# A change to a kernel

A Trainium2 kernel in raw Bass. Each change is traced through the code before it is run; then its result is given, and at the end why.

## The inputs

From the reference program:

~~~python
kernel_name = 'mk_decoder_preln_d1_seqx_r4_6592c0'
~~~

The reference program's inputs, by name, type and shape:

~~~text
x: float32 [32, 100, 256]
ctx_1024: float32 [32, 361, 256]
mask_Bx1x1xS2_if1: int32 [32, 1, 1, 361]
L0_attn_wq: float32 [1024, 256]
L0_attn_wk: float32 [1024, 256]
L0_attn_wv: float32 [1024, 256]
L0_attn_wo: float32 [256, 1024]
L0_xattn_Wq: float32 [256, 256]
L0_xattn_bq: float32 [256]
L0_xattn_Wk: float32 [256, 256]
L0_xattn_bk: float32 [256]
L0_xattn_Wv: float32 [256, 256]
L0_xattn_bv: float32 [256]
L0_xattn_Wo: float32 [256, 256]
L0_xattn_bo: float32 [256]
L0_ffn_centroids: float32 [8, 256]
L0_ffn_w1: float32 [8, 256, 1024]
L0_ffn_b1: float32 [8, 1024]
L0_ffn_w2: float32 [8, 1024, 256]
L0_ffn_b2: float32 [8, 256]
L0_ffn_gamma: float32 [8, 256]
L0_ffn_beta: float32 [8, 256]
~~~

## The kernel

This version passes the check below. Parts that the changes do not touch are left out, as marked.

~~~python
from contextlib import ExitStack
import concourse.bass as bass
from concourse import mybir
F32 = mybir.dt.float32
F32R = mybir.dt.float32r
I32 = mybir.dt.int32
U32 = mybir.dt.uint32
ALU = mybir.AluOpType
ACT = mybir.ActivationFunctionType
AX_X = mybir.AxisListType.X
B, S, D = 32, 100, 256
KD = D // 128
EPS = 1e-5
H1, HD1 = 16, 64
O1 = H1 * HD1
QUAD = 4
QUADS = B // QUAD
QT_TOK = QUAD * S
GH = 4
GB = H1 // GH
GQ = QUAD * GB
ROWS = S * O1 // HD1
NT = O1 // 128
# ... lines 24 to 32 left out
T = 256
# ... lines 34 to 41 left out
def constants(nc, c):
    with nc.semaphore("pool_step") as pool_step, nc.Block() as block:
        @block.gpsimd
        def _(pool):
# ... lines 46 to 68 left out
        def _(dve):
# ... lines 70 to 73 left out
def reach(eng, semaphore, value):
    if isinstance(value, int) and value <= 0:
        return
    eng.wait_ge(semaphore, value)
def at_batch(tensor, b, cols):
    if isinstance(b, int):
        return tensor[:, b, cols]
    return tensor[:, bass.ds(b, 1), cols].rearrange("p b d -> p (b d)")
def stage_for_cross_attention(c, ctx, nc):
    at = [0]
    def take(words):
        at[0] += words
        return c.stage[:, at[0] - words:at[0]]
    def weight():
        return take(KD * D).rearrange("p (k n) -> p k n", k=KD)
    c.wk_st, c.wv_st, c.wq_sb, c.wo_sb = weight(), weight(), weight(), weight()
    c.bq_sb, c.bk_sb, c.bv_sb = take(KD), take(KD), take(KD)
    c.bo_sb = take(D)[0:S]
    c.mask_t, c.key_dead, c.key_live = (take(3 * B)[0:KT[0]].rearrange("p (k b) -> p k b", k=3) for _ in range(3))
    c.mask_t = c.mask_t.bitcast(I32)
    c.mask_b = take(S2E)[0:B].bitcast(I32)
    c.bias_b = take(S2E)[0:B].bitcast(F32R)
    c.first_context = take(KD * S2).rearrange("p (k s) -> p k s", k=KD)
    for name in ("w2_loaded", "mask_cleared", "mask_t_loaded", "mask_b_loaded", "key_mask_ready", "bias_ready",
                 "bias_stored", "ctx_loaded", "q_cleared", "ones_stored"):
        c.cross[name] = ctx.enter_context(nc.semaphore(name + "_x"))
def self_attention(nc, c, x, wqkT, wvT, woT, v_dram, xs, cross):
    with ExitStack() as ctx:
        def sb(name, shape, dt=F32):
            return ctx.enter_context(nc.sbuf_tensor(name, shape, dt))
        def psum(name, shape, dt=F32):
            return ctx.enter_context(nc.psum_tensor(name, shape, dt))
        def sem(name):
            return ctx.enter_context(nc.semaphore(name))
        PAD = 256 - 2 * S
        w_stage = c.stage[:].rearrange("p (i k n) -> p i k n", i=2, k=KD)
        w_hi = sb("w_hi", [128, 4, KD, O1], F32R)
        w_lo = sb("w_lo", [128, 4, KD, O1], F32R)
# ... lines 112 to 118 left out
        q_t = sb("q_t", [128, 2, ROWS])
        k_t = sb("k_t", [128, 2, ROWS])
        v_tok = sb("v_tok", [S, 2, O1])
        v_ext = sb("v_ext", [S, QUAD, H1, HD1 + 1])
        q_hi = sb("q_hi1", [128, 2, GH * S], F32R)
        k_pair = sb("k_pair", [128, 2, GH * 2 * S + PAD], F32R)
        row_max = sb("row_max", [S, 2, 2, GH])
        diag = sb("diag", [S, 2, GH, S], F32R)
# ... lines 127 to 142 stand in the diff
        w_loaded = [sem(f"w_loaded{i}") for i in range(4)]
        w_hi_ready = sem("w_hi_ready")
        w_lo_ready = sem("w_lo_ready")
        vo_hi_ready = sem("vo_hi_ready")
        vo_lo_ready = sem("vo_lo_ready")
# ... lines 148 to 163 left out
        max_ready = sem("max_ready")
        diag_ready = sem("diag_ready")
        shifted_ready = sem("shifted_ready")
        probs_ready = sem("probs_ready")
        pv_ready = sem("pv_ready")
        recip_ready = sem("recip_ready")
# ... lines 170 to 176 stand in the diff
        FILLS = FV + 2 * QUAD
        EARLY = FQ + 10
        ORDER = [*range(EARLY), *range(FV, FV + 4), *range(EARLY, FV), *range(FV + 4, FILLS)]
# ... lines 180 to 185 left out
        def pair_keys(copy, r, a):
            rows = slice(64 * a, 64 * a + 64)
            out = k_pair[rows, r % 2, 0:GH * 2 * S].rearrange("p (h g j) -> p h g j", h=GH, g=2)[:, :, a, :]
            src = k_t[rows, r // GB, GH * S * (r % GB):GH * S * (r % GB + 1)]
# ... lines 190 to 194 left out
        ROUNDS = GQ // 2
        AHEAD = {ROUNDS + 1: (FQ, FQ + 1), ROUNDS + 2: (FQ + 2, FQ + 3)}
        TAIL = 3
        def batch_of(g):
            return 2 * (g // (2 * GB)) + g % 2
        def quarter_of(g):
            return g % (2 * GB) // 2
        def in_round(r):
            return (2 * r, 2 * r + 1) if 0 <= r < ROUNDS else ()
        def last_round_of_pair(r):
            return 0 <= r < ROUNDS and r % GB == GB - 1
        def spread(copy, f, a):
            t, dst = (f - FQ) // 2, (q_t if (f - FQ) % 2 == 0 else k_t)
            src = bank(f)[64 * a:64 * a + 64, 0:QT_TOK].rearrange("p (i s) -> p i s", s=S)
            for odd in range(2):
# ... lines 210 to 221 stand in the diff
            def load_x(q, landed):
                sp.dma_start(c.x[:, QUAD * q:QUAD * (q + 1), 0:D],
                             x[QUAD * q:QUAD * (q + 1)].rearrange("b s d -> s b d")).then_inc(landed, 16)
            load_x(0, x_first)
            sp.wait_ge(w_loaded[0], 16)
            load_x(1, x_second)
            for i, w in ((2, wvT), (3, woT)):
                sp.wait_ge(w_lo_ready, i - 1)
                sp.dma_start(w_stage[:, i % 2].rearrange("p k n -> p (k n)").rearrange(
                    "p (k n) -> p k n", n=w.shape[1]), w.rearrange("(k p) n -> p k n", p=128)
                             ).then_inc(w_loaded[i], 16)
            for q in range(2, QUADS):
                load_x(q, x_loaded)
            sp.wait_ge(x_loaded, 16 * (QUADS - 2))
            sp.dma_start(xs.rearrange("(k p) d -> p k d", p=128),
                         c.empty[:].unsqueeze(1).to_broadcast([128, SLOTS // 128, ROWW])).then_inc(c.xs_cleared, 16)
            def values_through(q):
                for pair in (0, 2):
                    for i in (pair, pair + 1):
                        b = q * QUAD + i
                        rows = v_dram[b] if isinstance(b, int) else v_dram[bass.ds(b, 1)].rearrange(
# ... lines 243 to 246 left out
                    for i in (pair, pair + 1):
                        b = q * QUAD + i
                        flat = v_dram[b].rearrange("s n -> (s n)") if isinstance(b, int) else (
                            v_dram[bass.ds(b, 1)].rearrange("b s n -> (b s n)"))
                        sp.wait_ge(v_stored[i], q * 16 + 16)
                        sp.dma_start(v_ext[:, i, :, 0:HD1], flat.rearrange("(h j d) -> j h d", j=S, d=HD1)
                                     ).then_inc(v_loaded[i], 16)
            def cross_inputs():
                sp.wait_ge(vo_lo_ready, 2)
                for dst, src in ((c.wk_st, cross["wk"]), (c.wv_st, cross["wv"]), (c.wq_sb, cross["wq"]),
                                 (c.wo_sb, cross["wo"])):
                    sp.dma_start(dst, src.rearrange("(k p) n -> p k n", p=128)).then_inc(c.cross["w2_loaded"], 16)
                for dst, src in ((c.bq_sb, cross["bq"]), (c.bk_sb, cross["bk"]), (c.bv_sb, cross["bv"]),
                                 (c.bo_sb, cross["bo"].rearrange("(o n) -> o n", o=1).to_broadcast([S, D]))):
                    sp.dma_start(dst, src).then_inc(c.cross["w2_loaded"], 16)
                sp.dma_start(c.first_context, cross["ctxT"][0].rearrange("(k p) s -> p k s", p=128)
                             ).then_inc(c.cross["ctx_loaded"], 16)
                sp.dma_start(cross["qd"].rearrange("p t r g s -> (p t r g s)").rearrange("(r n s) -> r n s", n=16, s=S),
                             c.empty[:, 0:S].unsqueeze(1).to_broadcast([128, 16, S])).then_inc(c.cross["q_cleared"], 16)
                sp.dma_start(cross["ones"], c.ones_f[:]).then_inc(c.cross["ones_stored"], 16)
                sp.wait_ge(c.cross["mask_cleared"], 2)
                for kt in range(3):
                    sp.dma_start(c.mask_t[0:KT[kt], kt, :], cross["maskT"][KT0[kt]:KT0[kt] + KT[kt], :]
                                 ).then_inc(c.cross["mask_t_loaded"], 16)
                sp.dma_start(c.mask_b[:, 0:S2], cross["mask"]).then_inc(c.cross["mask_b_loaded"], 16)
            values_through(0)
            cross_inputs()
            with sp.Fori(1, QUADS) as q:
                values_through(q)
            sp.wait_ge(c.cross["bias_ready"], 1)
            sp.dma_start(cross["kb"], c.bias_b.bitcast(F32)).then_inc(c.cross["bias_stored"], 16)
            sp.wait_ge(c.cross["bias_stored"], 16)
            sp.wait_ge(c.cross["ones_stored"], 16)
            sp.wait_ge(c.cross["q_cleared"], 16)
        @block.scalar
        def _(act):
            for i, w in enumerate((wqkT[:, 0:O1], wqkT[:, O1:2 * O1])):
                act.dma_start(w_stage[:, i], w.rearrange("(k p) n -> p k n", p=128)).then_inc(w_loaded[i], 16)
            for i in range(2):
                act.wait_ge(w_loaded[i], 16)
                act.copy(w_hi[:, i], w_stage[:, i]).then_inc(w_hi_ready, 1)
            def leading_bits(q):
                for k in range(KD):
                    act.wait_ge(filled, q * FILLS + (k + 1))
                    act.copy(x_hi[:, k], bank(k)[:, 0:QT_TOK]).then_inc(drained_act, 1)
            def heads_out(q, f):
                act.wait_ge(filled, q * FILLS + (PLACE[f] + 1))
                spread(act.copy, f, 0).then_inc(drained_act, 1)
            def values_out(q, f):
# ... lines 296 to 301 left out
                act.copy(v_tok[0:64, i % 2, 512 * v:512 * (v + 1)], bank(f)[0:64, :]).then_inc(drained_act, 1)
            def round_operands(q, r):
                if r >= 2:
                    act.wait_ge(scores_ready, q * GQ + 2 * (r - 1))
                pair_keys(act.copy, r, 0).then_inc(k_pair_act, 1)
                act.copy(q_hi[:, r % 2], q_t[:, r // GB, GH * S * (r % GB):GH * S * (r % GB + 1)]
                         ).then_inc(q_hi_ready, 1)
            def quad(q, last):
                for f in body_fills():
                    if f < FV:
                        heads_out(q, f)
                    else:
                        values_out(q, f)
                act.wait_ge(drained_act, q * FILLS + ROUNDS_FROM)
                act.wait_ge(drained_dve, q * FILLS + ROUNDS_FROM)
                if isinstance(q, int) and q == 0:
                    act.wait_ge(pairs_cleared, 1)
                round_operands(q, 0)
                for r in range(-1, ROUNDS + TAIL):
                    for f in values_in(r):
                        values_out(q, f)
                    if r == ROUNDS and not last:
                        leading_bits(q + 1)
                    for f in AHEAD.get(r, ()):
                        if not last:
                            heads_out(q + 1, f)
                    for g in in_round(r - 1):
                        act.wait_ge(shifted_ready, q * GQ + (g + 1))
                        if g >= 2:
                            act.wait_ge(pv_ready, q * GQ + (g - 1))
                        act.activation(probs[:, g % 2], ps_t[g % 2][0:S, 0:GH * S], ACT.Exp,
# ... lines 333 to 344 stand in the diff
            for f in range(FQ, FQ + 4):
                heads_out(0, f)
            quad(0, False)
            with act.Fori(1, QUADS - 1) as q:
                quad(q, False)
            quad(QUADS - 1, True)
        @block.gpsimd
        def _(pool):
            pool.memset(v_ext[:, :, :, HD1:HD1 + 1], 1.0).then_inc(ones_ready, 1)
            pool.memset(k_pair[:].bitcast(F32), 0.0).then_inc(pairs_cleared, 1)
            def inverse_root(q):
                pool.wait_ge(mv_ready, q * QUAD + QUAD)
                pool.sem_inc(pool_passed, 1)
# ... lines 358 to 360 left out
            def split_weights(n):
                pool.wait_ge(w_loaded[n + 2], 16)
                pool.tensor_copy(w_hi[:, n + 2], w_stage[:, n]).then_inc(vo_hi_ready, 1)
                pool.wait_ge(vo_hi_ready, n + 1)
                pool.tensor_tensor(w_lo[:, n + 2], w_stage[:, n], w_hi[:, n + 2].bitcast(F32),
                                   ALU.subtract).then_inc(vo_lo_ready, 1)
# ... lines 367 to 369 left out
            pool.wait_ge(vo_lo_ready, 2)
            pool.memset(c.mask_t, 0).then_inc(c.cross["mask_cleared"], 1)
            pool.memset(c.mask_b, 1).then_inc(c.cross["mask_cleared"], 1)
            def cross_masks():
                ready = c.cross["key_mask_ready"]
                pool.wait_ge(c.cross["mask_b_loaded"], 16)
                pool.tensor_scalar(c.bias_b, c.mask_b, 0.0, NEG, ALU.is_equal, ALU.mult
                                   ).then_inc(c.cross["bias_ready"], 1)
                pool.wait_ge(c.cross["mask_t_loaded"], 48)
                pool.tensor_scalar(c.key_dead, c.mask_t, 0.0, None, ALU.is_equal).then_inc(ready, 1)
# ... lines 380 to 397 stand in the diff
        @block.vector
        def _(dve):
            def add_stats(q, i):
                dve.bn_stats(stats[:, i], at_batch(c.x, q * QUAD + i, slice(0, D))).then_inc(stats_ready, 1)
            def moments(q):
                dve.wait_ge(stats_ready, q * QUAD + QUAD)
                dve.sem_inc(dve_passed, 1)
                for i in range(QUAD):
                    dve.bn_aggr(mv[:, i], stats[:, i]).then_inc(mv_ready, 1)
            def low_bits(i):
                dve.wait_ge(w_hi_ready, i + 1)
                dve.tensor_tensor(w_lo[:, i], w_stage[:, i % 2], w_hi[:, i].bitcast(F32),
                                  ALU.subtract).then_inc(w_lo_ready, 1)
# ... lines 411 to 415 left out
            def normalize(q, i):
                dve.wait_ge(rstd_ready, q + 1)
                dve.tensor_scalar(xn[:, i], at_batch(c.x, q * QUAD + i, slice(0, D)), mv[:, i, 0:1],
                                  rstd[:, i:i + 1], ALU.subtract, ALU.mult).then_inc(xn_ready, 1)
# ... lines 420 to 422 left out
            def trailing_bits(q):
                for k in range(KD):
                    dve.wait_ge(drained_act, q * FILLS + (k + 1))
                    dve.tensor_tensor(x_lo[:, k], bank(k)[:, 0:QT_TOK], x_hi[:, k].bitcast(F32),
                                      ALU.subtract).then_inc(drained_dve, 1)
# ... lines 428 to 439 left out
            def quad(q, last):
                for f in body_fills():
# ... lines 442 to 446 left out
                    if n == 0 and not last:
                        if not isinstance(q, int):
                            dve.wait_ge(x_loaded, 16 * (QUADS - 2))
# ... lines 450 to 459 left out
                if isinstance(q, int) and q == 0:
                    dve.wait_ge(pairs_cleared, 1)
                pair_keys(dve.tensor_copy, 0, 1).then_inc(k_pair_dve, 1)
                for r in range(-1, ROUNDS + TAIL):
                    for n, g in enumerate(in_round(r)):
                        dve.wait_ge(scores_ready, q * GQ + (g + 1))
                        if r >= 2:
                            dve.wait_ge(diag_ready, q * GQ + 2 * (r - 1))
# ... lines 468 to 481 stand in the diff
                        dve.wait_ge(pv_ready, q * GQ + (g + 1))
                        o = ps_o[g % 2][0:S, 0:GH * (HD1 + 1)].rearrange("p (h d) -> p h d", h=GH)
                        dve.reciprocal(recip[:, g % 2], o[:, :, HD1]).then_inc(recip_ready, 1)
                        dve.wait_ge(recip_ready, q * GQ + (g + 1))
                        if g >= 2:
                            dve.wait_ge(ot_ready, q * GQ + (g - 1))
                        dve.tensor_tensor(o_norm[:, g % 2].rearrange("p (h d) -> p h d", h=GH), o[:, :, 0:HD1],
                                          recip[:, g % 2].unsqueeze(2).to_broadcast([S, GH, HD1]),
                                          ALU.mult).then_inc(o_ready, 1)
                    if r == ROUNDS and not last:
# ... lines 492 to 495 left out
                    for g in in_round(r - 3):
                        if last_round_of_pair(r - 3):
                            i = batch_of(g)
                            dve.wait_ge(y_ready, q * QUAD + (i - i % 2 + 2))
                            xb = at_batch(c.x, q * QUAD + i, slice(0, D))
                            dve.tensor_tensor(xb, ps_y[i // 2][0:S, D * (i % 2):D * (i % 2 + 1)], xb,
                                              ALU.add).then_inc(x1_ready, 1)
# ... lines 503 to 512 left out
        def _(pe):
# ... lines 514 to 533 left out
            def quad(q, last):
# ... lines 535 to 545 left out
                def head(src, g, h):
                    i = batch_of(g)
                    lo, r = 64 * (i % 2), (quarter_of(g) * GH + h) * S
# ... lines 549 to 554 left out
                for r in range(-1, ROUNDS + TAIL):
# ... lines 556 to 576 left out
                    for g in in_round(r - 2):
# ... lines 578 to 580 left out
                        pe.wait_ge(probs_ready, q * GQ + (g + 1))
                        if g >= 2:
                            pe.wait_ge(o_ready, q * GQ + (g - 1))
# ... lines 584 to 588 left out
                    if r == ROUNDS and not last:
                        pe.wait_ge(max_ready, q * GQ + GQ)
                        turn_x(q + 1)
                    if r == ROUNDS + 1 and not last:
                        pe.wait_ge(probs_ready, q * GQ + GQ)
                        for f in AHEAD[r]:
                            heads_in(q + 1, f)
                    if r == ROUNDS + 2 and not last:
                        pe.wait_ge(x1_ready, q * QUAD + 2)
                        pe.wait_ge(o_ready, q * GQ + GQ)
                        for f in AHEAD[r]:
                            heads_in(q + 1, f)
                    pair = in_round(r - 1)
                    if pair and r >= 2:
                        pe.wait_ge(probs_ready, q * GQ + 2 * (r - 1))
                    for h in range(GH):
                        for g in pair:
                            pe.matmul(ps_t[g % 2][0:S, S * h:S * (h + 1)], head(k_t, g, h), head(q_t, g, h),
                                      start=(h == 0), stop=False, skip_group_check=True)
                    for g in pair:
                        pe.wait_ge(diag_ready, q * GQ + (g + 1))
                        pe.matmul(ps_t[g % 2][0:S, 0:GH * S], c.ones_r[0:S, 0:S],
                                  diag[:, g % 2].rearrange("p h j -> p (h j)"), start=False, stop=True,
                                  skip_group_check=True).then_inc(shifted_ready, 1)
# ... lines 613 to 624 stand in the diff
                                ins = split3(pe, ps_y[i // 2][0:S, D * (i % 2):D * (i % 2 + 1)], hi[:, t, :],
                                             lo[:, t, :], wo_hi[:, t, :], wo_lo[:, t, :], t == 0, t == NT - 1)
                            ins.then_inc(y_ready, 1)
                    for g in in_round(r - 2):
                        pe.wait_ge(o_ready, q * GQ + (g + 1))
# ... lines 630 to 636 stand in the diff
                        ins.then_inc(ot_ready, 1)
            turn_x(0)
            pe.wait_ge(w_lo_ready, 2)
            for f in range(FQ, FQ + 4):
                heads_in(0, f)
            quad(0, False)
            with pe.Fori(1, QUADS - 1) as q:
                quad(q, False)
            quad(QUADS - 1, True)
def row(b):
    return b if isinstance(b, int) else bass.ds(b, 1)
def cross_attention(nc, c, ctxT, kb_dram, kd, qd, ones_dram):
    with ExitStack() as ctx:
        def sb(name, shape, dt=F32):
            return ctx.enter_context(nc.sbuf_tensor(name, shape, dt))
        def psum(name, shape, dt=F32):
            return ctx.enter_context(nc.psum_tensor(name, shape, dt))
        def sem(name):
            return ctx.enter_context(nc.semaphore(name))
        KP = KT[0]
        wq_sb, wk_st, wv_st, wo_sb = c.wq_sb, c.wk_st, c.wv_st, c.wo_sb
        bq_sb, bk_sb, bv_sb, bo_sb, key_live = c.bq_sb, c.bk_sb, c.bv_sb, c.bo_sb, c.key_live
# ... lines 659 to 676 left out
        row_max = sb("row_max2", [S, 2, H2])
# ... lines 678 to 681 left out
        o_norm = sb("o_norm2", [S, D])
        o_t = sb("o_t2", [128, KD * S])
        ps_p = [psum(f"psb_p{i}", [128, 512]) for i in range(2)]
        ps_s = [psum(f"psb_s{i}", [128, 512]) for i in range(2)]
# ... lines 686 to 694 stand in the diff
        ones_placed = sem("ones_placed")
        pad_ready = sem("pad_ready")
        ctx_loaded = [c.cross["ctx_loaded"], sem("ctx_loaded1")]
        c_hi_ready = sem("c_hi_ready")
# ... lines 699 to 723 left out
        max_ready = sem("max2_ready")
        shifted_ready = sem("shifted2_ready")
# ... lines 726 to 730 left out
        o_ready = sem("o2_ready")
        ot_ready = sem("ot2_ready")
        ot_copied = sem("ot2_copied")
        y_ready = sem("y2_ready")
# ... lines 735 to 759 left out
        def bank_free(pe, b, f):
# ... lines 761 to 767 left out
            if not isinstance(b, int) or b >= -3:
                emptied(pe, b, f)
        def more(b, ahead):
            return not isinstance(b, int) or b + ahead < B
        block = ctx.enter_context(nc.Block())
        @block.sync
        def _(sp):
            def ones(n):
                return ones_dram.rearrange("r n -> (r n)")[0:n].rearrange("(o n) -> o n", o=1)
            def context(b, p):
                reach(sp, c_lo_ready, b - 1)
                src = ctxT[row(b)].rearrange("o (k p) s -> p (o k) s", p=128) if not isinstance(b, int) else (
                    ctxT[b].rearrange("(k p) s -> p k s", p=128))
                sp.dma_start(c_t[p], src).then_inc(ctx_loaded[p], 16)
            context(1, 1)
            sp.dma_start(q2[96:97].rearrange("p b u g s -> p (b u g s)").bitcast(F32),
                         ones(16 * 2 * S)).then_inc(ones_placed, 16)
            sp.dma_start(k2[97:98].rearrange("p b u g n -> p (b u g n)").bitcast(F32),
                         ones(16 * S2E)).then_inc(ones_placed, 16)
            def store(b, p):
                for half in range(2):
                    reach(sp, packed[p][half], (b - p) * (PACKS * 8))
                sp.wait_ge(q_lo_ready, b + 1)
                for t in range(2):
                    for a in range(2):
                        rows = slice(64 * a, 64 * a + 64)
                        sp.dma_start(qd[p, t, rows, :, S * a:S * (a + 1)],
                                     q_st[rows, p, t].bitcast(F32)).then_inc(q_stored, 16)
                sp.wait_ge(k_lo_ready, b * 2 + 2)
                sp.dma_start(kd[p].rearrange("t r n -> r t n"),
                             k_st[:, p].rearrange("r t g n -> r t (g n)").bitcast(F32)).then_inc(k_stored, 16)
            def bias_of(b, p, half):
# ... lines 800 to 803 left out
                sp.dma_start(k2[96:97, p, us].rearrange("p u g n -> p (u g) n").bitcast(F32),
                             bias.unsqueeze(1).to_broadcast([1, 4, S2E])).then_inc(packed[p][half], 16)
            def pack(b, p, half):
# ... lines 807 to 811 left out
                for at, src in ((0, queries[0:32]), (32, queries)):
                    sp.dma_start(q2[at:at + src.shape[0], p, us].rearrange("p u g s -> p (u g s)").bitcast(F32),
                                 src).then_inc(ready, 16)
# ... lines 815 to 817 left out
                for at, src in ((0, keys), (64, keys[0:32])):
                    sp.dma_start(k2[at:at + src.shape[0], p, us].rearrange("p u g n -> p (u g n)").bitcast(F32),
                                 src).then_inc(ready, 16)
# ... lines 821 to 837 left out
        def _(pool):
            pool.memset(c_hi[:, :, :, S2:S2E].bitcast(F32), 0.0).then_inc(pad_ready, 1)
            pool.memset(c_lo[:, :, :, S2:S2E].bitcast(F32), 0.0).then_inc(pad_ready, 1)
            def split_context(b, p):
# ... lines 842 to 844 left out
                pool.sem_inc(pool_passed, 1)
                pool.tensor_copy(c_hi[:, p, :, 0:S2], c_t[p]).then_inc(c_hi_ready, 1)
                pool.wait_ge(c_hi_ready, b + 1)
                pool.tensor_tensor(c_lo[:, p, :, 0:S2], c_t[p], c_hi[:, p, :, 0:S2].bitcast(F32),
                                   ALU.subtract).then_inc(c_lo_ready, 1)
            def inverse_root(b):
                pool.wait_ge(mv_ready, b + 1)
                pool.sem_inc(pool_passed, 1)
                pool.tensor_scalar(var_eps[:], mv[:, 1:2], EPS, None, ALU.add).then_inc(eps_added, 1)
                pool.wait_ge(eps_added, b + 1)
                pool.tensor_tensor(rstd[:], var_eps[:], c.minus_half[0:S, 0:1], ALU.pow).then_inc(rstd_ready, 1)
            def add_output_bias(b):
                pool.wait_ge(xn_ready, b + 1)
                pool.sem_inc(pool_passed, 1)
                xb = at_batch(c.x, b, slice(0, D))
                pool.tensor_tensor(xb, xb, bo_sb, ALU.add).then_inc(bo_added, 1)
            def live(b, p):
                reach(pool, pv_ready, (b - 2) * 4 + 4)
                pool.sem_inc(pool_passed, 1)
                col = key_live[:, :, b:b + 1] if isinstance(b, int) else key_live[:, :, bass.ds(b, 1)]
                pool.tensor_copy(v_ext[:, p, :, :, HD2:HD2 + 1].rearrange("p k h o -> p k (h o)"),
                                 col.to_broadcast([KP, 3, H2])).then_inc(live_ready, 1)
# ... lines 867 to 882 left out
                if more(b, 3):
                    split_context(b + 3, 1 - p)
            over_batches(pool, step)
        @block.scalar
        def _(act):
            act.wait_ge(w_loaded, 16 * 8)
            act.copy(wk_hi[:], wk_st).then_inc(w_hi_ready, 1)
            act.copy(wv_hi[:], wv_st).then_inc(w_hi_ready, 1)
            def x_turned(b, pp):
                act.wait_ge(xt_filled, b + 1)
                reach(act, q_filled, b)
                act.copy(x_t[:], bank(pp, XT)[:, 0:KD * S]).then_inc(xt_copied, 1)
            def queries(b, pp):
                act.wait_ge(q_filled, b + 1)
                reach(act, q_stored, (b - 1) * 64)
                for g in range(KD):
                    ins = act.activation(q_st[:, pp, 0, g], bank(pp, Q0)[:, S * g:S * (g + 1)], ACT.Identity,
                                         bias=bq_sb[:, g:g + 1])
                ins.then_inc(q_hi_ready, 1)
            def keys(b, pp, g):
                act.wait_ge(k_filled, b * 2 + (g + 1))
                reach(act, k_stored, (b - 1) * 16)
                act.activation(k_st[:, pp, 0, g], bank(pp, KEYS[g])[:, 0:S2E], ACT.Identity,
                               bias=bk_sb[:, g:g + 1]).then_inc(k_hi_ready, 1)
# ... lines 907 to 914 left out
            def maxima(b, p, half):
# ... lines 916 to 921 left out
                act.dma_start(q2[97:98, p, 2 * half:2 * half + 2].rearrange("p u g (a s) -> p (u g a) s", a=2).bitcast(F32),
                              neg_max[:, half].unsqueeze(1).bitcast(F32)).then_inc(max_placed[half], 16)
# ... lines 924 to 994 left out
        def _(dve):
# ... lines 996 to 1062 left out
            def step(b, p):
# ... lines 1064 to 1091 left out
                if not (isinstance(b, int) and b < 2):
# ... lines 1093 to 1100 left out
            route_stats(B - 2)
            quotients(B - 1)
            residual(B - 1)
            route_stats(B - 1)
        @block.tensor
        def _(pe):
            pe.wait_ge(w_loaded, 16 * 8)
            pe.wait_ge(w_lo_ready, 1)
            pe.wait_ge(pad_ready, 2)
            def turn_x(b, p):
                bank_free(pe, b, XT)
                pe.wait_ge(xn_ready, fill_of(b, XT) + 1)
                for k in range(KD):
                    ins = pe.transpose(bank(p, XT)[:, S * k:S * (k + 1)], xn[:, 128 * k:128 * (k + 1)],
                                       c.ident[0:S, 0:S])
# ... lines 1116 to 1155 left out
            def shifted(b, p, u, kt):
# ... lines 1157 to 1164 left out
                ins.then_inc(shifted_ready, 1)
# ... lines 1166 to 1177 left out
            def turn_raw(b):
                pe.wait_ge(raw_copied, b + 1)
                reach(pe, x2_ready, b)
                for u in range(4):
                    ins = pe.transpose(ps_f[0:S, 128 * u:128 * (u + 1)], o_raw[:, S * u:S * (u + 1)], c.ident[:])
                ins.then_inc(raw_turned, 1)
            def turn_out(b):
                pe.wait_ge(o_ready, b + 1)
                for k in range(KD):
                    ins = pe.transpose(ps_f[:, S * k:S * (k + 1)], o_norm[:, 128 * k:128 * (k + 1)],
                                       c.ident[0:S, 0:S])
                ins.then_inc(ot_ready, 1)
            def project(b):
                pe.wait_ge(ot_copied, b + 1)
                for k in range(KD):
                    ins = pe.matmul(ps_f[0:S, 0:D], o_t[:, S * k:S * (k + 1)], wo_sb[:, k, :],
                                    start=(k == 0), stop=(k == KD - 1))
                ins.then_inc(y_ready, 1)
            keys(-2, 0, 0)
# ... lines 1197 to 1289 left out
def expert_buffers(nc, c, ctx):
    def sb(name, shape):
        return ctx.enter_context(nc.sbuf_tensor(name, shape, F32))
# ... lines 1293 to 1300 left out
    c.w_loaded = [ctx.enter_context(nc.semaphore(f"w4_loaded{p}")) for p in range(2)]
# ... lines 1302 to 1309 left out
def route(nc, c, centT, xs, w1, w2, gamma, beta, b1, b2, centroids):
    with ExitStack() as ctx:
        def sb(name, shape, dt=F32):
            return ctx.enter_context(nc.sbuf_tensor(name, shape, dt))
        def psum(name, shape, dt=F32):
            return ctx.enter_context(nc.psum_tensor(name, shape, dt))
        def sem(name):
            return ctx.enter_context(nc.semaphore(name))
# ... lines 1318 to 1365 left out
        def _(sp):
# ... lines 1367 to 1376 left out
        def _(pool):
# ... lines 1378 to 1402 left out
        def _(act):
# ... lines 1404 to 1411 left out
        def _(pe):
# ... lines 1413 to 1441 left out
        def _(dve):
# ... lines 1443 to 1479 left out
            src, step, k = totals, 1, 0
            while step < B:
                dst = scan[k % 2]
                dve.tensor_copy(dst[:, 0:step], src[:, 0:step])
                link(dve.tensor_tensor(dst[:, step:B], src[:, step:B], src[:, 0:B - step], ALU.add))
                src, step, k = dst, 2 * step, k + 1
# ... lines 1486 to 1489 left out
            while step < E:
                dst = ends[j % 2]
# ... lines 1492 to 1507 left out
def experts(nc, c, xs, w1, w2, out):
    with ExitStack() as ctx:
        def sb(name, shape, dt=F32):
            return ctx.enter_context(nc.sbuf_tensor(name, shape, dt))
        def psum(name, shape, dt=F32):
            return ctx.enter_context(nc.psum_tensor(name, shape, dt))
        def sem(name):
            return ctx.enter_context(nc.semaphore(name))
# ... lines 1516 to 1532 left out
        y = sb("y", [128, NH, D])
        res = sb("res", [128, 2, NH, D])
# ... lines 1535 to 1543 stand in the diff
        eps_added = sem("eps4_added")
        rstd_ready = sem("rstd4_ready")
        feats_ready = sem("feats4_ready")
# ... lines 1547 to 1559 left out
        y_ready = sem("y4_ready")
# ... lines 1561 to 1572 left out
        def _(sp):
            def load_rows(j, p):
                reach(sp, xf_ready, j - 1)
                reach(sp, token_ready, j - 1)
                src = xs[j * T:(j + 1) * T, :] if isinstance(j, int) else xs[bass.ds(j * T, T), :]
                sp.dma_start(rows[:, p], src.rearrange("(t r) d -> r t d", r=128)).then_inc(rows_loaded[p], 16)
# ... lines 1579 to 1588 left out
        def _(pool):
# ... lines 1590 to 1618 left out
        def _(act):
# ... lines 1620 to 1644 left out
        def _(dve):
# ... lines 1646 to 1718 left out
        def _(pe):
# ... lines 1720 to 1754 left out
def build(nc, ins, out):
    c = Shared()
    with ExitStack() as ctx:
        def sb(name, shape, dt=F32):
            return ctx.enter_context(nc.sbuf_tensor(name, shape, dt))
        c.x = sb("x_all", [S, B, ROWW])
        c.ident = sb("ident", [128, 128])
        c.neg_ident = sb("neg_ident", [128, 128])
        c.ones_f = sb("ones_f", [128, 128])
        c.ones_r = sb("ones_r", [128, 128], F32R)
        c.before = sb("before", [S, S])
# ... lines 1766 to 1768 left out
        c.minus_half = sb("minus_half", [128, B])
        v_dram = nc.dram_tensor("v_rows", (B, S, O1), F32, kind="Internal").ap()
        xs = nc.dram_tensor("routed_rows", (SLOTS, ROWW), F32, kind="Internal").ap()
# ... lines 1772 to 1777 stand in the diff
        qd = nc.dram_tensor("packed_queries", (2, 2, 128, KD, 2 * S), F32, kind="Internal").ap()
        ones_dram = nc.dram_tensor("ones_rows", (128, 128), F32, kind="Internal").ap()
        c.stage = sb("stage", [128, 2 * KD * O1])
        c.cross = {}
        stage_for_cross_attention(c, ctx, nc)
        cross = {"ctxT": ins["contextT"], "mask": ins["mask"], "maskT": ins["maskT"], "wq": ins["wq2T"],
                 "wk": ins["wk2T"], "wv": ins["wv2T"], "wo": ins["wo2T"], "bq": ins["bq"], "bk": ins["bk"],
                 "bv": ins["bv"], "bo": ins["bo"], "qd": qd, "kb": kb_dram, "ones": ones_dram}
        self_attention(nc, c, ins["x"], ins["wqkT"], ins["wvT"], ins["woT"], v_dram, xs, cross)
        cross_attention(nc, c, ins["contextT"], kb_dram, kd, qd, ones_dram)
        with ExitStack() as late:
            expert_buffers(nc, c, late)
            route(nc, c, ins["centT"], xs, ins["w1"], ins["w2"], ins["gamma"], ins["beta"], ins["b1"], ins["b2"],
                  ins["centroids"])
            experts(nc, c, xs, ins["w1"], ins["w2"], out.rearrange("b s d -> (b s) d"))
def kernel(**inputs):
# ... lines 1794 to 1824 left out
    arrays, ins = {}, {}
# ... lines 1826 to 1828 left out
        ins[name] = nc.dram_tensor(f"in_{name}", v.shape, _mybir.dt.from_np(v.dtype), kind="ExternalInput").ap()
# ... lines 1830 to 1833 left out
~~~

## The check

Each version is built for the chip and then run in the instruction-level simulator with its race detector on. The run must end, and the outputs must be finite and agree with the reference within bounds. A version can fail by a data race, a semaphore race, a deadlock, NaN or inf, wrong values, a read of memory that it has not written, or a refusal by the build. The simulator fills memory that was never written with NaN and refuses most reads of bytes that still belong to an earlier tile.

## Change 1, to the kernel above

~~~diff
--- before.py
+++ after.py
@@ -127,16 +127,18 @@
         probs = sb("probs", [S, 2, GH * S])
         recip = sb("recip", [S, 2, GH])
         o_norm = sb("o_norm", [S, 2, GH * HD1])
-        o_hi = sb("o_hi", [128, 2, ROWS // 2], F32R)
-        o_lo = sb("o_lo", [128, 2, ROWS // 2], F32R)
+        o_hi = sb("o_hi", [128, 2, NT, S], F32R)
+        o_lo = sb("o_lo", [128, 2, NT, S], F32R)
+        SQ = S // GB
+        o_part = c.stage[:, 2 * KD * O1 - 4 * SQ * NT:2 * KD * O1].rearrange("p (u g c) -> p u g c", u=2, g=2)
         ps_p = [psum(f"ps_p{i}", [128, 512]) for i in range(2)]
         ps_s = [psum(f"ps_s{i}", [128, 512]) for i in range(2)]
         ps_t = [psum(f"ps_t{i}", [128, 512]) for i in range(2)]
         ps_o = [psum("ps_o", [128, 512]), ps_p[1]]
         ps_ot = psum("ps_ot", [128, 512])
         ps_y = [ps_p[0], ps_ot]
-        dve_passed = sem("dve_passed_a")
-        pool_passed = sem("pool_passed_a")
+        dve_passed = c.dve_passed
+        pool_passed = c.pool_passed
         x_first = sem("x_first")
         x_second = sem("x_second")
         x_loaded = sem("x_loaded")
@@ -170,7 +172,8 @@
         o_ready = sem("o_ready")
         ot_ready = sem("ot_ready")
         ot_copied_act = sem("ot_copied_act")
-        ot_copied_dve = sem("ot_copied_dve")
+        o_hi_ready = sem("o_hi_ready")
+        o_lo_ready = sem("o_lo_ready")
         y_ready = sem("y_ready")
         x1_ready = sem("x1_ready")
         FQ, FV = KD, KD + 2 * NT
@@ -210,12 +213,10 @@
                 out = dst[64 * odd:64 * odd + 64, :, :].rearrange("p i (s c) -> p i s c", c=H1)[:, :, :, 2 * t + a]
                 ins = copy(out, src[:, odd::2, :])
             return ins
-        def turned_part(g, a, odd):
+        def turned_part(r, a, odd):
             src = ps_ot[64 * a:64 * a + 64, 0:4 * S].rearrange("p (g w k two) -> p g w k two", g=2, w=2, two=2)
-            base = quarter_of(g) * GH * S // 2
-            hi, lo = (t[64 * odd:64 * odd + 64, :, base:base + GH * S // 2].rearrange(
-                "p g (w a k) -> p g w a k", w=2, a=2)[:, :, :, a, :] for t in (o_hi, o_lo))
-            return src[:, :, :, :, odd], hi, lo
+            dst = o_part[64 * odd:64 * odd + 64, r % 2].rearrange("p g (w a k) -> p g w a k", w=2, a=2)
+            return dst[:, :, :, a, :], src[:, :, :, :, odd]
         block = ctx.enter_context(nc.Block())
         @block.sync
         def _(sp):
@@ -333,12 +334,13 @@
                                        scale=HD1 ** -0.5).then_inc(probs_ready, 1)
                     for g in in_round(r - 2)[0:1]:
                         act.wait_ge(ot_ready, q * GQ + (g + 2))
-                        if g == 2 * GB:
-                            act.wait_ge(y_ready, q * QUAD + 2)
+                        if isinstance(q, int) and q == 0 and r - 2 < 2:
+                            act.wait_ge(vo_lo_ready, 2)
+                        else:
+                            act.wait_ge(o_lo_ready, q * ROUNDS + (r - 3))
                         for a in range(2):
                             for odd in range(2):
-                                src, hi, _ = turned_part(g, a, odd)
-                                act.copy(hi, src).then_inc(ot_copied_act, 1)
+                                act.copy(*turned_part(r - 2, a, odd)).then_inc(ot_copied_act, 1)
                     if -1 <= r < ROUNDS - 2:
                         round_operands(q, r + 2)
             leading_bits(0)
@@ -380,18 +382,33 @@
                 pool.wait_ge(ready, 1)
                 pool.tensor_scalar(c.key_live, c.key_dead, 0.0, None, ALU.is_equal).then_inc(ready, 1)
                 pool.wait_ge(ready, 2)
+            def split_outputs(q, r):
+                s0 = SQ * (r % GB)
+                hi, lo = (t[:, :, :, s0:s0 + SQ] for t in (o_hi, o_lo))
+                src = o_part[:, r % 2].rearrange("p g (s t) -> p g t s", t=NT)
+                pool.wait_ge(ot_copied_act, q * 2 * GQ + 4 * (r + 1))
+                if r % GB == 0:
+                    reach(pool, y_ready, q * QUAD + 2 * (r // GB))
+                pool.sem_inc(pool_passed, 1)
+                pool.tensor_copy(hi, src).then_inc(o_hi_ready, 1)
+                pool.wait_ge(o_hi_ready, q * ROUNDS + (r + 1))
+                pool.tensor_tensor(lo, src, hi.bitcast(F32), ALU.subtract).then_inc(o_lo_ready, 1)
             def quad(q, last):
                 if not last:
                     inverse_root(q + 1)
-                for g in range(GQ):
-                    pool.wait_ge(max_ready, q * GQ + (g - g % 2 + 2))
-                    if g >= 2:
-                        pool.wait_ge(shifted_ready, q * GQ + (g - 1))
-                    pool.tensor_tensor(diag[:, g % 2],
-                                       c.neg_ident[0:S, 0:S].unsqueeze(1).to_broadcast([S, GH, S]),
-                                       row_max[:, g // 2 % 2, g % 2].unsqueeze(2).to_broadcast([S, GH, S]),
-                                       ALU.mult).then_inc(diag_ready, 1)
-            with pool.Fori(0, QUADS - 1) as q:
+                for r in range(ROUNDS + TAIL):
+                    if r >= 3:
+                        split_outputs(q, r - 3)
+                    for g in in_round(r):
+                        pool.wait_ge(max_ready, q * GQ + (g - g % 2 + 2))
+                        if g >= 2:
+                            pool.wait_ge(shifted_ready, q * GQ + (g - 1))
+                        pool.tensor_tensor(diag[:, g % 2],
+                                           c.neg_ident[0:S, 0:S].unsqueeze(1).to_broadcast([S, GH, S]),
+                                           row_max[:, g // 2 % 2, g % 2].unsqueeze(2).to_broadcast([S, GH, S]),
+                                           ALU.mult).then_inc(diag_ready, 1)
+            quad(0, False)
+            with pool.Fori(1, QUADS - 1) as q:
                 quad(q, False)
             cross_masks()
             quad(QUADS - 1, True)
@@ -468,14 +485,6 @@
                         dve.reduce_max(row_max[:, r % 2, :, 2 * n:2 * n + 2].rearrange("p g h -> p h g"),
                                        ps_s[n][0:S, :].rearrange("p (h j) -> p h j", h=2)[:, :, 0:2 * S].rearrange(
                                            "p h (g j) -> p h g j", g=2), AX_X).then_inc(max_ready, 1)
-                    for g in in_round(r - 3)[0:1]:
-                        if g == 2 * GB:
-                            dve.wait_ge(y_ready, q * QUAD + 2)
-                        for a in range(2):
-                            dve.wait_ge(ot_copied_act, q * 2 * GQ + (2 * g + 2 * a + 2))
-                            for odd in range(2):
-                                src, hi, lo = turned_part(g, a, odd)
-                                dve.tensor_tensor(lo, src, hi.bitcast(F32), ALU.subtract).then_inc(ot_copied_dve, 1)
                     for f in values_in(r):
                         values_out(q, f)
                     for g in in_round(r - 2):
@@ -613,12 +622,12 @@
                     for g in in_round(r - 3):
                         if last_round_of_pair(r - 3):
                             i = batch_of(g)
-                            pe.wait_ge(ot_copied_dve, q * 2 * GQ + 2 * (2 * (r - 3) + 2))
+                            pe.wait_ge(o_lo_ready, q * ROUNDS + (r - 2))
                             if i >= 2:
                                 pe.wait_ge(x1_ready, q * QUAD + 2)
                             if isinstance(q, int) and q == 0:
                                 pe.wait_ge(vo_lo_ready, 2)
-                            hi, lo = (t[:, i % 2, :].rearrange("p (s t) -> p t s", t=NT) for t in (o_hi, o_lo))
+                            hi, lo = (t[:, i % 2] for t in (o_hi, o_lo))
                             wo_hi, wo_lo = (w[:, 3].rearrange("p k n -> p (k n)").rearrange(
                                 "p (t n) -> p t n", n=D) for w in (w_hi, w_lo))
                             for t in range(NT):
@@ -630,7 +639,7 @@
                         if g == 0:
                             reach(pe, x1_ready, q * QUAD)
                         if g >= 2:
-                            pe.wait_ge(ot_copied_dve, q * 2 * GQ + 2 * (g - g % 2))
+                            pe.wait_ge(ot_copied_act, q * 2 * GQ + 2 * (g - g % 2))
                         for w in range(2):
                             ins = pe.transpose(ps_ot[:, 2 * S * (g % 2) + S * w:2 * S * (g % 2) + S * (w + 1)],
                                                o_norm[:, g % 2, 128 * w:128 * (w + 1)], c.ident[0:S, 0:S])
@@ -686,9 +695,9 @@
         ps_t = [psum(f"psb_t{i}", [128, 512]) for i in range(2)]
         ps_o = psum("psb_o", [128, 512])
         ps_f = psum("psb_f", [128, 512])
-        act_passed = sem("act_passed")
-        dve_passed = sem("dve_passed")
-        pool_passed = sem("pool_passed")
+        act_passed = c.act_passed
+        dve_passed = c.dve_passed
+        pool_passed = c.pool_passed
         w_loaded = c.cross["w2_loaded"]
         w_hi_ready = sem("w2_hi_ready")
         w_lo_ready = sem("w2_lo_ready")
@@ -1535,9 +1544,9 @@
         ps_x = psum("psd_x", [128, KD * T])
         ps_h = [psum(f"psd_h{i}", [128, 512]) for i in range(4)]
         ps_y = [psum(f"psd_y{i}", [128, 512]) for i in range(NH)]
-        act_passed = sem("act_passed4")
-        dve_passed = sem("dve_passed4")
-        pool_passed = sem("pool_passed4")
+        act_passed = c.act_passed
+        dve_passed = c.dve_passed
+        pool_passed = c.pool_passed
         rows_loaded = [sem(f"rows4_loaded{p}") for p in range(2)]
         stats_ready = sem("stats4_ready")
         mv_ready = sem("mv4_ready")
@@ -1772,6 +1781,9 @@
         c.tile_expert = sb("tile_expert", [1, TILES + 1], I32)
         c.empty = sb("empty", [128, ROWW])
         c.xs_cleared = ctx.enter_context(nc.semaphore("xs_cleared"))
+        c.act_passed = ctx.enter_context(nc.semaphore("act_passed"))
+        c.dve_passed = ctx.enter_context(nc.semaphore("dve_passed"))
+        c.pool_passed = ctx.enter_context(nc.semaphore("pool_passed"))
         constants(nc, c)
         kb_dram = nc.dram_tensor("key_bias_rows", (B, S2E), F32, kind="Internal").ap()
         kd = nc.dram_tensor("packed_keys", (2, 2, 128, KD * S2E), F32, kind="Internal").ap()
~~~

### Trace

1. The hunks in order.
- `o_hi`/`o_lo` go from `[128, 2, ROWS // 2]` to `[128, 2, NT, S]`. `SQ` and `o_part` are new, the latter a view on the tail of `c.stage`. `dve_passed`/`pool_passed` become shared.
- `ot_copied_dve` is replaced by `o_hi_ready` and `o_lo_ready`.
- `turned_part` now returns an `o_part` destination and a `ps_ot` source.
- ACT waits on `vo_lo_ready` or `o_lo_ready`, then copies `ps_ot` to `o_part`.
- Pool gains `split_outputs`, runs rounds up to `ROUNDS + TAIL`, and has quad 0 peeled.
- DVE loses the low-part subtraction.
- PE waits on `o_lo_ready` before the projection and on `ot_copied_act` before the transposes.
- The later phases take `c.*_passed`, which `build` creates.

2. Shapes. NT = 1024/128 = 8, GB = 4 and SQ = 25. One `c` run is 25*8 = 200 words, and `w a k` gives 2*2*50 = 200. The source is 400 = 2*2*50*2. The old index inside a quarter was w*100 + a*50 + k, read as `(s t)` with t = 8. Pool reads `p g (s t) -> p g t s` and writes columns `s0:s0+25` of `[g, t, s]`, with s0 = 0, 25, 50, 75. The PE slice `t[:, i % 2]` is [128, 8, 100], so `hi[:, t, :]` has the same elements as before. The layout is consistent.

3. Operands. `split_outputs` runs on Pool over SBUF only, and the PSUM read stays on ACT, so the rule that GpSimd has no PSUM access is kept. Each operand has three free dims (g, t, s), as many as the removed DVE subtraction had in g, w, k. `hi` is bitcast to F32 for the subtract, and `pool.wait_ge(o_hi_ready, q * ROUNDS + (r + 1))` sits between writer and reader.

4. Is an `o_part` slot overwritten before Pool has read it? ACT in round R = r-2 waits for q*8 + R - 1.
- q=0, R=2: count 1, split 0 done, slot 0 free.
- q=0, R=7: count 6, split 5 done, slot 1 free.
- q=1, R=0: count 7, split 6 of quad 0 done, slot 0 free.
- q=1, R=1: count 8, split 7 done.

For q=0 and R=0, 1 the wait is `vo_lo_ready` 2, which ends the last weight reads of `w_stage`. Slot reuse is ordered.

5. Is `o_hi` overwritten while PE reads it? At r=0 Pool waits for y_ready q*4, and at r=4 for q*4+2. PE increments `y_ready` once per batch, four per quad. At q=1, r=0 this needs 4, all of quad 0. Rounds 1 to 3 follow on the same queue. Ordered.

6. `ps_ot` reuse. ACT adds four to `ot_copied_act` per round, 32 per quad. PE at g=2 waits for q*32+4, and at g=14 for q*32+28. For g=0, x1_ready q*4 covers the earlier projection in that bank. The projection for i >= 2 writes `ps_ot` after o_lo_ready q*8+8, which follows all copies. With the DVE reader gone, no reader lacks a wait.

7. Deadlock? In iteration r Pool does split r-3 and then the diagonals of round r. Split 4 is in iteration 7 and needs y_ready 2, which PE gives in its iteration 6 after o_lo_ready 4, from Pool iteration 6. ACT in round R needs split R-2, in Pool iteration R+1, after diag R. Diag R needs shifted for round R-1 from PE iteration R and maxima of round R, whose operands ACT prepared in iteration R-2. Every edge points back. Splits 5 to 7 of a quad are in iterations 8 to 10, before the next `inverse_root`. No cycle appears.

8. The `_passed` semaphores are incremented after waits. No printed line waits on them; the left-out lines may. If none do, sharing them is harmless, and nothing printed settles it further.

9. Who else owns the bytes of `o_part`? `c.stage` has 2*2*1024 = 4096 words. The view is words 4096 - 800 = 3296 to 4096. `stage_for_cross_attention` takes from word 0: four weights 2048, three biases 6, `bo` 256 (total 2310), three masks of 96 (total 2598), then `S2E` twice, then `first_context` of 2*S2. S2 is defined in a left-out line. The region stays below 3296 only if 2*S2E + 2*S2 <= 698, so S2 <= 174.

10. What do the printed lines say about S2? The masks hold three key tiles: `for kt in range(3)` with `KT[kt]` rows on at most 128 partitions, and the column copied into `v_ext` is broadcast to `[KP, 3, H2]`. Three tiles are needed only above 256 keys; up to 256, two would do. With S2 = 257 and S2E = 258 the total is 2598 + 516 + 514 = 3628, and `first_context` is words 3114 to 3628. With 300 and 300 it is 3198 to 3798. Either range crosses 3296. Capacity 4096 allows about 374, so these sizes fit the passing version. Only an odd choice of short tiles would escape the overlap.

11. Is the overlap ordered? SP in `cross_inputs` waits for `vo_lo_ready` 2 and the value stores of quad 0, then runs `sp.dma_start(c.first_context, ...)` once. The ACT copies into `o_part` start in quad 0, round 0, behind `vo_lo_ready` and `ot_ready`, and continue through quad 7. Neither ACT nor Pool waits on `ctx_loaded` in a printed line, and SP has no printed wait on `ot_copied_act` or `o_lo_ready` before this DMA. A DMA and an ACT write therefore meet on the same SBUF words with no order. The Trainium skill (page on DMA) gives only the completion semaphore as an order for a transfer, and nothing in the new code uses it.

12. If the race went unreported, seven more quads of copies would replace the first context and the cross-attention of batch 0 would be wrong. That comes later than the detector's report.

13. Weighing. The handshakes among ACT, Pool and PE close. The open fault is the `o_part` tail lying over `c.first_context`, dependent on the unprinted S2 but strongly implied by three key tiles. The forecast is a data race in the self-attention phase between the context DMA and the ACT copies (or Pool reads) of `o_part`. Wrong values rank second.

Verdict before the run: it fails with a data race (chance of passing: 24 in 100).

### Result

The version failed with a data race.

~~~text
RaceCondition: Single-core race (core 0)
WRITE(stage) without proper synchronization with prior op READ(stage) which is Pool instruction #39, but this WRITE is only synchronized with Pool instructions through #31. The current op is SDMA packets on HWDGE queue of SP (qSPDynamicHW) engines 0,1,2,3,4,5,6,7,8,9,10,11,12,13,14,15 (#27 on engine 0).
Prior Instruction I-962 :  PL TensorTensor wait:S[o_hi_ready]>=1 out=[dt.float32r@o_lo_set:[[1600, 128], [100, 16], [1, 25]]] in=[dt.float32@stage_set+3296:[[4096, 128], [200, 2], [1, 8], [8, 25]], dt.float32@o_hi_set:[[1600, 128], [100, 16], [1, 25]]] op=AluOpType.subtract  update:S[o_lo_ready]++1
Current Instruction I-137 :  SP DMACopy out=[dt.float32@stage_set+3322:[[4096, 128], [361, 2], [1, 361]]] in=[dt.float32@in_contextT_set:[[361, 128], [46208, 2], [1, 361]]] queue=qSPDynamicHW mode=Copy oob_is_err=True cce_op=AluOpType.bypass single_packet=False ant_dge_precooked=True  update:S[ctx_loaded_x]+=16
  Fi
~~~

## Trying a fix

Steps 9 to 11 found it: `stage_set+3322` is `c.first_context`, row 361, crossing `o_part` from 3296; the DMA lacks order after Pool #39. `bias_b` also overlaps, at 3296 to 3322. Both must follow split 64; a separate 3200-byte buffer is likely too large.

~~~diff
--- before.py
+++ after.py
@@ -261,6 +261,4 @@
                                  (c.bo_sb, cross["bo"].rearrange("(o n) -> o n", o=1).to_broadcast([S, D]))):
                     sp.dma_start(dst, src).then_inc(c.cross["w2_loaded"], 16)
-                sp.dma_start(c.first_context, cross["ctxT"][0].rearrange("(k p) s -> p k s", p=128)
-                             ).then_inc(c.cross["ctx_loaded"], 16)
                 sp.dma_start(cross["qd"].rearrange("p t r g s -> (p t r g s)").rearrange("(r n s) -> r n s", n=16, s=S),
                              c.empty[:, 0:S].unsqueeze(1).to_broadcast([128, 16, S])).then_inc(c.cross["q_cleared"], 16)
@@ -275,4 +273,7 @@
             with sp.Fori(1, QUADS) as q:
                 values_through(q)
+            sp.wait_ge(o_lo_ready, QUADS * ROUNDS)
+            sp.dma_start(c.first_context, cross["ctxT"][0].rearrange("(k p) s -> p k s", p=128)
+                         ).then_inc(c.cross["ctx_loaded"], 16)
             sp.wait_ge(c.cross["bias_ready"], 1)
             sp.dma_start(cross["kb"], c.bias_b.bitcast(F32)).then_inc(c.cross["bias_stored"], 16)
@@ -411,6 +412,7 @@
             with pool.Fori(1, QUADS - 1) as q:
                 quad(q, False)
+            quad(QUADS - 1, True)
+            pool.wait_ge(o_lo_ready, QUADS * ROUNDS)
             cross_masks()
-            quad(QUADS - 1, True)
         @block.vector
         def _(dve):
~~~

`QUADS * ROUNDS` is 64, the number of splits, and each split waits for its ACT copies. The context DMA and the `bias_b` write therefore follow every use of `o_part`. SP waits for `bias_ready` only after its value loads, so no cycle arises. No space is added. The remaining risks are a left-out early user of the context or masks, and a fault in the later rounds or the shared semaphores that the first race hid. Chance of passing: 84 in 100.

The patched version passed the check.

The pass bears out the overlap and its order; the patched version was not run on a chip. The patch cures the fault. It gives up loading the first context right after the value transfers of quad 0, and making the key masks and `bias_b` before the last quad. No run tested `pool.wait_ge(o_lo_ready, QUADS * ROUNDS)` alone. "Both must follow split 64" is exact for the context, which reaches into both slots of `o_part`. It is one split too strict for `bias_b`, whose overlap lies in slot 0 (words 3296 to 3696), last read by split 63. The key masks lie below word 3296 and needed no move; they moved only because they are made in `cross_masks` too. "likely too large" guesses at left-out sizes.

## Why change 1 failed

Two live uses of the same words need an order; the rule comes from the code and the message. Before the change, the turned outputs went from `ps_ot` straight into `o_hi` and `o_lo`, tensors of their own, and the last reads of `c.stage` as self-attention scratch ended at `vo_lo_ready` 2. SP's one wait for that count therefore protected every later load.

A chip would be harmed (not run). Later quads' ACT copies overwrite the staged context that batch 0 needs, and the DMA can overwrite `o_part` before Pool reads it.

The trace in hindsight. The forecast was right. Steps 9 to 11 decided it, and they hold: the stage sum, three key tiles, then the missing wait before the context DMA.

Step 10 inferred S2 from the tile count. The message settles it at 361, and the overlap is 3322 to 4044. Of the two accesses that step 13 names, the reported one is the Pool read. Step 9 passed over `bias_b`, whose last 26 words also lie in `o_part`. Step 8 rested on left-out lines; the patched version keeps the shared semaphores and passes. The wrong values of step 12 share the cause. In the patched version the words still overlap, but their uses are ordered.

To carry over. When a change takes scratch space as a view of a shared staging tensor, add up every other carving of that tensor in words. Where one overlaps, check that its fills and its last reads are ordered against every use of the scratch.
